# A change to a kernel

A Trainium2 kernel in raw Bass. Each change is traced through the code before it is run; then its result is given, and at the end why.

## The inputs

From the reference program:

~~~python
kernel_name = 'mk_metaformer_d4_conv_nhwc128_r4_2532b5'
~~~

The reference program's inputs, by name, type and shape:

~~~text
x: float32 [1, 128, 128, 32]
L0_conv_ln_in_w: float32 [32]
L0_conv_ln_in_b: float32 [32]
L0_conv_Wga: float32 [32, 32]
L0_conv_bga: float32 [32]
L0_conv_Wla: float32 [32, 32]
L0_conv_bla: float32 [32]
L0_conv_Wgb: float32 [32, 32]
L0_conv_bgb: float32 [32]
L0_conv_Wlb: float32 [32, 32]
L0_conv_blb: float32 [32]
L0_conv_ln_o_w: float32 [32]
L0_conv_ln_o_b: float32 [32]
L0_conv_Wgo: float32 [32, 32]
L0_conv_bgo: float32 [32]
L0_conv_Wlo: float32 [32, 32]
L0_conv_blo: float32 [32]
L0_ffn_gate_w: float32 [16, 32]
L0_ffn_gate_b: float32 [16]
L0_ffn_weight1: float32 [16, 33, 128]
L0_ffn_weight2: float32 [16, 129, 32]
L1_conv_mask: float32 [1, 128, 128]
L1_conv_w_ap: float32 [32, 32]
L1_conv_b_ap: float32 [32]
L1_conv_w_ag: float32 [32, 32]
L1_conv_b_ag: float32 [32]
L1_conv_w_bp: float32 [32, 32]
L1_conv_b_bp: float32 [32]
L1_conv_w_bg: float32 [32, 32]
L1_conv_b_bg: float32 [32]
L1_conv_w_g: float32 [32, 32]
L1_conv_b_g: float32 [32]
L1_conv_w_z: float32 [32, 32]
L1_conv_b_z: float32 [32]
L1_conv_ln_in_w: float32 [32]
L1_conv_ln_in_b: float32 [32]
L1_conv_ln_out_w: float32 [32]
L1_conv_ln_out_b: float32 [32]
L1_ffn_W: float32 [32, 32]
L1_ffn_V: float32 [32, 32]
L1_ffn_gamma: float32 [32]
L1_ffn_beta: float32 [32]
L2_conv_W: float32 [9, 32, 32]
L2_ffn_W: float32 [32, 32]
L2_ffn_V: float32 [32, 32]
L2_ffn_gamma: float32 [32]
L2_ffn_beta: float32 [32]
L3_conv_norm_g: float32 [32]
L3_conv_norm_b: float32 [32]
L3_conv_w1: float32 [32, 64]
L3_conv_b1: float32 [64]
L3_conv_w2: float32 [32, 64]
L3_conv_b2: float32 [64]
L3_conv_wg: float32 [32, 32]
L3_conv_bg: float32 [32]
L3_conv_onorm_g: float32 [32]
L3_conv_onorm_b: float32 [32]
L3_conv_wo: float32 [32, 32]
L3_conv_bo: float32 [32]
L3_ffn_router_w: float32 [32, 8]
L3_ffn_router_b: float32 [8]
L3_ffn_expert_w: float32 [8, 32, 32]
L3_ffn_expert_b: float32 [8, 32]
~~~

## The kernel

This version passes the check below. Parts that the changes do not touch are left out, as marked.

~~~python
from contextlib import ExitStack
import concourse.bass as bass
from concourse import mybir
from concourse.alu_op_type import AluOpType as ALU
F32 = mybir.dt.float32
BF16 = mybir.dt.bfloat16
I32 = mybir.dt.int32
ACT = mybir.ActivationFunctionType
AX = mybir.AxisListType
N = 128
C = 32
G, S = 4, 32
NC = N * C
GC = G * C
BANK = 512
Q = 4
SQ = S // Q
E0, K0, H0 = 16, 8, 128
SEG = N // E0
SEGI = N // SEG
SEGT = SEGI * N
E3 = 8
TAPS = 9
CHUNK = 32
NCH = NC // CHUNK
ROUNDS = 2
GENERAL_ROUNDS = G * NCH - ROUNDS
EPS, EPS_C = 1e-5, 1e-6
TRIS = ("L0", "L1", "L3")
POOL_CONSTS = 13
DVE_CONSTS = 9
PAR_LOADS = 16 * 6
SCAN_COPIES = 36
FAR = 1.0e30
FIXED_TOL = 2.0 ** -22
PAR = {}
# ... lines 37 to 46 left out
NPAR = _at
ROW = {}
# ... lines 49 to 53 left out
NROW = _at
class Stage:
    def __init__(self, name, src, dst, scratch, eps, e2):
        self.name, self.s, self.at = name, {}, {}
        self.src, self.dst, self.scratch = src, dst, scratch
        self.eps, self.e2 = eps, e2
        self.ready = None
        self.wbank = 0
def build(nc, x_d, par_d, row_d, mask_d, w1_d, w2_d, w2l_d, out_d):
    with ExitStack() as ctx:
        def sb(name, shape, dt=F32):
            return ctx.enter_context(nc.sbuf_tensor(name, shape, dt))
        def sem(name):
            return ctx.enter_context(nc.semaphore(name))
        XR = sb("x_rows", [N, NC])
        XC = sb("x_cols", [N, NC])
        Z = sb("z", [N, NC])
        SQR = sb("squares", [N, NC])
        ZT = sb("z_t", [GC, S, N])
        AB = sb("ab", [N, 2 * NC])
        AT = ZT
        GATE = sb("gate", [N, NC])
        SIG = sb("sig", [N, 2, 2 * GC])
        TMP = sb("tmp", [N, 2, 2 * BANK])
# ... lines 78 to 81 left out
        ident = sb("ident", [N, N])
# ... lines 83 to 90 left out
        shift = sb("shift", [N, N])
        eps = sb("eps", [N, 4])
# ... lines 93 to 103 left out
        PSUM = ctx.enter_context(nc.psum_tensor("psum", [N, 8 * BANK], F32))
        def bank(b, cols=BANK, n=1):
            return PSUM[:, b * BANK:b * BANK + (n - 1) * BANK + cols]
        def blocks(t):
            return t[:, 0:NC].rearrange("p (g s c) -> p g s c", g=G, s=S)
        def pcol(name, rows=GC):
            a, n = PAR[name]
            return par[0:rows, a:a + n]
        def prow(name):
            a, n = ROW[name]
            return row[0:1, a:a + n]
# ... lines 115 to 121 left out
        X_LOADED = [[(x_in, 16 * (q + 1))] for q in range(Q)]
        families = {
# ... lines 124 to 126 left out
            "tri": "zt_ps:8 zt:8 proj:32 sig:32 gate_ps:8 gate:8 lin:32 k_ps:8 k_act:4 k_dve:4 kt_ps:8 kt_act:4 kt_dve:4"
                   " o_ps:8 o_sq:8 o_sum:8 o_std:8 o_rstd:8 o_rg:8 o_mul:8 xg:8 xb:8 done:8",
            "turn_x": "ps:8 act:4 dve:4",
            "rec": "w_dve:3 w_pe:1 wx_ps:8 wx:8 bn:4 bnc:2 bn_ps:3 std1:1 bnw:5 step_ps:64 step_y:65 edge_ps:2"
                   " edge:2 chk:3 chk_ps:1 flag:3 y_ps:8 done:8",
        }
        shared = {}
        def stage(name, kinds, own="", src=None, dst=None, scratch=None, eps=0, e2=0.0):
            L = Stage(name, src, dst, scratch, eps, e2)
            for kind in kinds.split():
                if kind not in shared:
                    shared[kind] = [0, {}]
                    for word in families[kind].split():
                        shared[kind][1][word.split(":")[0]] = sem(f"{kind}_{word.split(':')[0]}")
                before, sems = shared[kind]
                shared[kind][0] += 1
                for word in families[kind].split():
                    key, n = word.split(":")
                    L.s[key], L.at[key] = sems[key], before * int(n)
            for key in own.split():
                L.s[key], L.at[key] = sem(f"{name}_{key}"), 0
            return L
        def wait_all(eng, levels):
            for s, v in levels:
                eng.wait_ge(s, v)
        t0 = stage("L0", "norm weights tri", "at_ps at_act at_dve", src=XR, scratch=XC, eps=0, e2=EPS)
        v0 = stage("V0", "turn_x", src=XR, dst=XC)
        f0 = stage("F0", "norm turn", "w_dve lg_ps lg_act pad top cand_ps cand fin mk_ps mk sel exp tot_ps tot w wt_ps"
                   " wt_act wt_dve pool_ps pl plt_ps plt h_ps h o_ps outm_ps outm y_ps done", src=XC, eps=1, e2=0.0)
        t1 = stage("L1", "norm weights tri", "ab", src=XC, scratch=XR, eps=0, e2=EPS)
        r1 = stage("R1", "norm turn rec", "g_ps g_y g_edge_ps g_edge", src=XC, eps=1, e2=0.0)
        v1 = stage("V1", "turn_x", src=XC, dst=XR)
        sc = stage("SC", "norm turn", "pads w_dve w_pool conv row y_ps done", src=XR, eps=2, e2=0.0)
        v2 = stage("V2", "turn_x", src=XR, dst=XC)
        r2 = stage("R2", "norm turn rec", "g_ps g_y g_edge_ps g_edge", src=XC, eps=1, e2=0.0)
        t3 = stage("L3", "norm weights tri", src=XC, scratch=XR, eps=0, e2=EPS)
        f3 = stage("F3", "norm turn", "w_dve w_pe rt_ps rt top diff sg e_ps e_mul e_half e_sum done", src=XC, eps=1, e2=0.0)
        x_done = lambda L: [(L.s["done"], L.at["done"] + S // 4)]
# ... lines 165 to 169 left out
        r1.ready = x_done(t1)
# ... lines 171 to 173 left out
        r2.ready = turned(v2)
        t3.ready = x_done(r2)
        f3.ready = x_done(t3)
        def ln_parts():
            return [stats[:, k, :].rearrange("p (q s g) -> p q s g", q=Q, g=G) for k in range(4)]
        def over_c(t):
            return t.unsqueeze(3).to_broadcast([N, SQ, G, C])
        def by_block(t):
            return t[:, 0:NC].rearrange("p (s g c) -> p s g c", g=G, s=S)
        def ln_dve(dve, L):
            X4 = by_block(L.src) if L is sc else blocks(L.src).rearrange("p g s c -> p s g c")
            Z4, SQ4 = by_block(Z), by_block(SQR)
            SUM, MEAN, SS, RSTD = ln_parts()
            def centre(q):
                wait_all(dve, X_LOADED[q] if L.ready is None else L.ready)
                r = slice(SQ * q, SQ * (q + 1))
                dve.tensor_reduce(SUM[:, q], X4[:, r], AX.X, ALU.add).then_inc(L.s["sum"], 1)
                dve.wait_ge(L.s["sum"], L.at["sum"] + q + 1)
                dve.tensor_scalar(MEAN[:, q], SUM[:, q], 1.0 / C, None, ALU.mult).then_inc(L.s["mean"], 1)
                dve.wait_ge(L.s["mean"], L.at["mean"] + q + 1)
                dve.tensor_tensor(Z4[:, r], X4[:, r], over_c(MEAN[:, q]), ALU.subtract).then_inc(L.s["centred"], 1)
            def variance(q):
                r = slice(SQ * q, SQ * (q + 1))
                dve.wait_ge(L.s["square"], L.at["square"] + q + 1)
                dve.tensor_reduce(SS[:, q], SQ4[:, r], AX.X, ALU.add).then_inc(L.s["sumsq"], 1)
            def inverse(q):
                dve.wait_ge(L.s["std"], L.at["std"] + q + 1)
                dve.reciprocal(RSTD[:, q], SUM[:, q]).then_inc(L.s["rstd"], 1)
# ... lines 202 to 209 left out
        def ln_act(act, L):
            Z4, SQ4 = by_block(Z), by_block(SQR)
            SUM, _, SS, _ = ln_parts()
            def square(q):
                r = slice(SQ * q, SQ * (q + 1))
                act.wait_ge(L.s["centred"], L.at["centred"] + q + 1)
                act.activation(SQ4[:, r], Z4[:, r], ACT.Square).then_inc(L.s["square"], 1)
            def deviation(q):
                act.wait_ge(L.s["sumsq"], L.at["sumsq"] + q + 1)
                act.activation(SUM[:, q], SS[:, q], ACT.Sqrt, bias=eps[:, L.eps:L.eps + 1],
                               scale=(1.0 + L.e2) / C).then_inc(L.s["std"], 1)
            act.wait_ge(const_pool, POOL_CONSTS)
            square(0)
# ... lines 223 to 226 left out
        def ln_pool(pool, L):
            Z4 = by_block(Z)
            RSTD = ln_parts()[3]
            for q in range(Q):
                r = slice(SQ * q, SQ * (q + 1))
                pool.wait_ge(L.s["rstd"], L.at["rstd"] + q + 1)
                pool.wait_ge(L.s["square"], L.at["square"] + q + 1)
                pool.tensor_tensor(Z4[:, r], Z4[:, r], over_c(RSTD[:, q]), ALU.mult).then_inc(L.s["z"], 1)
        def turn_pe(pe, L, b, src, ps="zt_ps", act="zt_act", dve="zt_dve"):
            if b >= 2:
                pe.wait_ge(L.s[dve if b % 2 else act], L.at[dve if b % 2 else act] + b // 2)
            for k in range(4):
                m = pe.transpose(bank(b % 2)[:, k * N:(k + 1) * N], src(4 * b + k), ident[:, :])
            m.then_inc(L.s[ps], 1)
        def turn_copy(eng, L, b, dst, done, ps="zt_ps"):
            eng.wait_ge(L.s[ps], L.at[ps] + b + 1)
            if b % 2:
                eng.tensor_copy(dst, bank(b % 2)).then_inc(L.s[done], 1)
            else:
                eng.activation(dst, bank(b % 2), ACT.Copy).then_inc(L.s[done], 1)
        def block_of(t):
            return lambda s: t[:, s * GC:(s + 1) * GC]
        def turn_z_pe(pe, L):
            for b in range(S // 4):
                pe.wait_ge(L.s["z"], L.at["z"] + b // 2 + 1)
                turn_pe(pe, L, b, block_of(Z))
        def turn_z_act(act, L):
            for b in range(0, S // 4, 2):
                turn_copy(act, L, b, ZT[:, 4 * b:4 * b + 4, :], "zt_act")
        def turn_z_dve(dve, L):
            for b in range(1, S // 4, 2):
                turn_copy(dve, L, b, ZT[:, 4 * b:4 * b + 4, :], "zt_dve")
        def consts_pool(pool):
            pool.memset(ident[:, :], 0.0).then_inc(const_pool, 1)
            pool.wait_ge(const_pool, 1)
            pool.affine_select(out=ident[:, :], in_=ident[:, :], compare_op=ALU.not_equal, fill=1.0, base=0,
                               pattern=[[-1, N]], channel_multiplier=1).then_inc(const_pool, 1)
            pool.memset(shift[:, :], 0.0).then_inc(const_pool, 1)
            pool.wait_ge(const_pool, 3)
            pool.affine_select(out=shift[:, :], in_=shift[:, :], compare_op=ALU.not_equal, fill=1.0, base=C,
                               pattern=[[-1, N]], channel_multiplier=1).then_inc(const_pool, 1)
            for k, v in enumerate((EPS_C * EPS, EPS, EPS_C)):
                pool.memset(eps[:, k:k + 1], v).then_inc(const_pool, 1)
            pool.memset(ones[:, :], 1.0).then_inc(const_pool, 1)
            pool.memset(onesf[:, :], 1.0).then_inc(const_pool, 1)
# ... lines 272 to 274 left out
        def consts_dve(dve):
            dve.wait_ge(const_pool, POOL_CONSTS)
            i3 = ident[:, :]
            dve.tensor_reduce(d32[:, :], i3.rearrange("p (g c) -> p c g", g=G), AX.X, ALU.add).then_inc(const_dve, 1)
            dve.tensor_reduce(m4[:, :], i3.rearrange("p (g c) -> p g c", g=G), AX.X, ALU.add).then_inc(const_dve, 1)
            dve.tensor_reduce(d16[:, :], i3.rearrange("p (s e) -> p e s", e=E0), AX.X, ALU.add).then_inc(const_dve, 1)
            dve.tensor_reduce(m8[:, :], i3.rearrange("p (s e) -> p s e", e=E0), AX.X, ALU.add).then_inc(const_dve, 1)
            dve.wait_ge(const_dve, 4)
            g_c = [N, G, C]
            dve.tensor_scalar(cent[:, :].rearrange("p (g c) -> p g c", g=G), m4[:, :].unsqueeze(2).to_broadcast(g_c),
                              -1.0 / C, None, ALU.mult).then_inc(const_dve, 1)
            dve.wait_ge(const_dve, 5)
            dve.tensor_tensor(cent[:, :], cent[:, :], ident[:, :], ALU.add).then_inc(const_dve, 1)
            dve.tensor_scalar(same32[:, :, :], d32[:, :].unsqueeze(1).to_broadcast(g_c), 1.0 / G, None, ALU.mult)\
                .then_inc(const_dve, 1)
            dve.tensor_copy(same16[:, :, :], d16[:, :].unsqueeze(1).to_broadcast([N, SEG, E0])).then_inc(const_dve, 1)
            dve.tensor_copy(e16[:, :, :], d16[0:E0, :].unsqueeze(1).to_broadcast([E0, SEG, E0])).then_inc(const_dve, 1)
            dve.wait_ge(par_in, PAR_LOADS)
        def split_bias(dve, L, src, n, level):
            sm = L.s["w_dve"]
            level += L.at["w_dve"]
            dve.tensor_copy(part16[:, 0, 0:n], src).then_inc(sm, 1)
            dve.wait_ge(sm, level + 1)
            dve.tensor_tensor(part[:, 0, 0:n], src, part16[:, 0, 0:n], ALU.subtract).then_inc(sm, 1)
            dve.wait_ge(sm, level + 2)
            dve.tensor_copy(part16[:, 1, 0:n], part[:, 0, 0:n]).then_inc(sm, 1)
# ... lines 301 to 305 left out
        TRI_W_END = 16
        def tri_weights_dve(dve, L):
# ... lines 308 to 310 left out
            dve.tensor_scalar(wotmp[:, GC:], pcol(f"{l}_wo"), pcol(f"{l}_low"), None, ALU.mult).then_inc(sm, 1)
            dve.wait_ge(sm, L.at["w_dve"] + 2)
            dve.tensor_tensor(wotmp[:, 0:GC].rearrange("p (g c) -> p g c", g=G),
                              wotmp[:, GC:].unsqueeze(1).to_broadcast([GC, G, C]),
# ... lines 315 to 331 left out
        def tri_weights_pe(pe, L):
            l = L.name
            pe.wait_ge(par_in, PAR_LOADS)
            pe.wait_ge(const_dve, DVE_CONSTS)
            pe.matmul(bank(L.wbank)[0:96, 0:160], pcol(f"{l}_lnb", C).to_broadcast([C, 96]), pcol(f"{l}_w", C),
                      start=True, stop=False)
            pe.matmul(bank(L.wbank)[0:96, 0:160], onesf[:, 0:96], prow(f"{l}_b"), start=False, stop=True)
            pe.matmul(bank(L.wbank)[:, 160:192], pcol(f"{l}_lob", C).to_broadcast([C, N]), pcol(f"{l}_wo", C),
                      start=True, stop=False)
            pe.matmul(bank(L.wbank)[:, 160:192], onesf[:, :], prow(f"{l}_bo"), start=False, stop=True)
            pe.wait_ge(L.s["w_dve"], L.at["w_dve"] + 3)
            pe.matmul(bank(L.wbank)[:, 192:320], cent[:, :], wotmp[:, 0:GC], start=True, stop=True).then_inc(L.s["w_pe"], 1)
        LIN = BANK // 2
        KB = [2, 3, 4, 5]
        GB = [6, 7]
# ... lines 347 to 393 left out
            def out_project(b):
                pe.wait_ge(L.s["kt_dve" if b % 2 else "kt_act"], L.at["kt_dve" if b % 2 else "kt_act"] + b // 2 + 1)
                if b >= 3:
                    pe.wait_ge(L.s["o_mul"], L.at["o_mul"] + b - 2)
                for k in range(4):
                    m = pe.matmul(PSUM[:, (2 + 2 * (b % 3)) * BANK + k * 2 * GC:(2 + 2 * (b % 3)) * BANK + (k + 1) * 2 * GC],
                                  ZT[:, 4 * b + k, :], wo[l][:, :, :], start=True, stop=True)
                m.then_inc(L.s["o_ps"], 1)
# ... lines 402 to 408 left out
        def o_bank(b):
            o = (2 + 2 * (b % 3)) * BANK
            return PSUM[:, o:o + 2 * BANK].rearrange("p (s w f) -> p s w f", s=4, w=2)
        def k_copy(eng, L, b):
            eng.wait_ge(L.s["k_ps"], L.at["k_ps"] + b + 1)
            out = Z[:, :].rearrange("p (s g c) -> p c g s", g=G, c=C)[:, 4 * b:4 * b + 4]
            src = bank(KB[b % 4]).rearrange("p (c g s) -> p c g s", c=4, g=G)
            if b % 2:
                eng.tensor_copy(out, src).then_inc(L.s["k_dve"], 1)
            else:
                eng.activation(out, src, ACT.Copy).then_inc(L.s["k_act"], 1)
        def tri_act(act, L):
            def zt_copy(b):
                act.wait_ge(L.s["zt_ps"], L.at["zt_ps"] + b + 1)
                act.activation(ZT[:, 4 * b:4 * b + 4, :], bank(b % 2), ACT.Copy).then_inc(L.s["zt"], 1)
# ... lines 424 to 440 left out
            def out_square(b):
                act.wait_ge(L.s["o_ps"], L.at["o_ps"] + b + 1)
                act.activation(SQR[:, b * BANK:(b + 1) * BANK].rearrange("p (s f) -> p s f", s=4),
                               o_bank(b)[:, :, 1, :], ACT.Square).then_inc(L.s["o_sq"], 1)
            def out_deviation(b):
                act.wait_ge(L.s["o_sum"], L.at["o_sum"] + b + 1)
                act.activation(stats[:, 0, 16 * b:16 * b + 16], stats[:, 2, 16 * b:16 * b + 16], ACT.Sqrt,
                               bias=eps[:, 1:2], scale=1.0 / C).then_inc(L.s["o_std"], 1)
# ... lines 449 to 473 left out
            def out_sum(b):
                dve.wait_ge(L.s["o_sq"], L.at["o_sq"] + b + 1)
                dve.tensor_reduce(stats[:, 2, 16 * b:16 * b + 16],
                                  SQR[:, b * BANK:(b + 1) * BANK].rearrange("p (n c) -> p n c", c=C), AX.X, ALU.add)\
                    .then_inc(L.s["o_sum"], 1)
# ... lines 479 to 499 left out
        def tri_pool(pool, L):
            X4 = blocks(L.src)
            XB = L.scratch
# ... lines 503 to 530 left out
        def turn_x_pe(pe, V):
            src = V.src[:, :].rearrange("p (n c) -> p c n", c=C)
            wait_all(pe, V.ready)
            for b in range(C // 4):
                if b >= 4:
                    pe.wait_ge(V.s["dve" if b % 2 else "act"], V.at["dve" if b % 2 else "act"] + b // 2 - 1)
                for k in range(4):
                    m = pe.transpose(bank(b % 4)[:, k * N:(k + 1) * N], src[:, 4 * b + k, :], ident[:, :])
                m.then_inc(V.s["ps"], 1)
        def turn_x_copy(eng, V, odd):
            dst = V.dst[:, :].rearrange("p (n c) -> p c n", c=C)
            for b in range(odd, C // 4, 2):
                eng.wait_ge(V.s["ps"], V.at["ps"] + b + 1)
                src = bank(b % 4).rearrange("p (c n) -> p c n", c=4)
                if odd:
                    eng.tensor_copy(dst[:, 4 * b:4 * b + 4, :], src).then_inc(V.s["dve"], 1)
                else:
                    eng.activation(dst[:, 4 * b:4 * b + 4, :], src, ACT.Copy).then_inc(V.s["act"], 1)
        LOG = AB[:, 0:SEGT + K0]
        REPL = AB[:, SEGT + K0:2 * (SEGT + K0)]
        PROB = SQR[:, 0:SEGT]
        WGT = SQR[:, SEGT:2 * SEGT]
        WT = GATE[:, 0:SEGI * N].rearrange("p (i f) -> p i f", i=SEGI)
        PM = TMP[:, 0, 0:SEG * C].rearrange("p (s c) -> p s c", s=SEG)
# ... lines 555 to 564 left out
        def f0_weights_dve(dve):
            v = gw[:, :, :].rearrange("p q (b r e) -> p q b r e", b=G, r=2)
            for q in range(2):
                dve.tensor_tensor(v[:, q, :, q, :], pcol("gate").unsqueeze(1).to_broadcast([GC, G, E0]),
                                  m4[:, :].unsqueeze(2).to_broadcast([GC, G, E0]), ALU.mult).then_inc(f0.s["w_dve"], 1)
        def f0_pe(pe):
            L = f0
# ... lines 572 to 616 left out
            pe.wait_ge(L.s["plt"], L.at["plt"] + 2)
            pe.matmul(bank(6)[:, 0:C], o2[:, :, :], ident[0:C, 0:C], start=True, stop=True).then_inc(L.s["outm_ps"], 1)
            pe.wait_ge(L.s["outm"], L.at["outm"] + 1)
            for b in range(SEGI // 2):
# ... lines 621 to 627 left out
        def f0_act(act):
            L = f0
# ... lines 630 to 642 left out
        def f0_pool(pool):
            pool.memset(LOG[:, SEGT:], -FAR).then_inc(f0.s["pad"], 1)
            pool.wait_ge(f0.s["pad"], 1)
            pool.memset(hid[C:C + 1, 0, :], 1.0).then_inc(f0.s["pad"], 1)
            pool.wait_ge(f0.s["pad"], 2)
        def f0_dve(dve):
            L = f0
            turn_z_dve(dve, L)
            dve.wait_ge(L.s["lg_act"], L.at["lg_act"] + 4)
            dve.wait_ge(L.s["pad"], L.at["pad"] + 2)
            dve.max(top[:, 0, :], LOG[:, 0:SEGT]).then_inc(L.s["top"], 1)
            dve.wait_ge(L.s["cand_ps"], L.at["cand_ps"] + 1)
            nk = SEG * K0
            dve.tensor_copy(cand[:, 0, 0:nk], bank(6)[0:E0, 0:nk]).then_inc(L.s["cand"], 1)
            dve.wait_ge(L.s["cand"], L.at["cand"] + 1)
            dve.max(cand[:, 1, 0:K0], cand[:, 0, 0:nk]).then_inc(L.s["fin"], 1)
            dve.wait_ge(L.s["fin"], L.at["fin"] + 1)
            dve.match_replace(out=cand[:, 2, 0:nk], in_to_replace=cand[:, 1, 0:K0], in_values=cand[:, 0, 0:nk],
# ... lines 661 to 669 left out
            dve.wait_ge(L.s["mk"], L.at["mk"] + 2)
            dve.tensor_reduce(top[:, 1, :], seg.rearrange("p s k -> p k s"), AX.X, ALU.add).then_inc(L.s["sel"], 1)
            dve.wait_ge(L.s["sel"], L.at["sel"] + 1)
            dve.tensor_tensor(top[:, 2, :], top[:, 1, :], top[:, 0, :], ALU.mult).then_inc(L.s["sel"], 1)
# ... lines 674 to 694 left out
            dve.wait_ge(L.s["pl"], L.at["pl"] + 1)
            dve.tensor_reduce(pool32[:, :], PM.rearrange("p s c -> p c s"), AX.X, ALU.add).then_inc(L.s["pl"], 1)
            dve.wait_ge(L.s["plt_ps"], L.at["plt_ps"] + 1)
            dve.tensor_copy(hid[0:C, 0, :], bank(3)[0:C, 0:E0]).then_inc(L.s["plt"], 1)
# ... lines 699 to 712 left out
        Y = AB[:, 0:NC + 1]
        starts = Y[:, 0:NC:CHUNK]
        old = sb("old", [GC, 2, NCH])
        bns = sb("bns", [GC, 8, 6])
        mv = sb("mv", [GC, 12])
        flag_f = sb("flag_f", [1, 2])
        flag_i = sb("flag_i", [1, 1], I32)
        wbn = sb("wbn", [GC, GC])
        wbnt = sb("wbnt", [GC, GC])
        rec_w = {}
        for L in (r1, r2):
            rec_w[L.name] = {k: sb(f"{L.name}_{k}", [GC, GC]) for k in ("wbd", "wraw", "vt")}
            rec_w[L.name] |= {"wbn": wbn, "wbnt": wbnt}
        def rec_weights_dve(dve, L):
            W = rec_w[L.name]
            for name, key in (("W", "wbd"), ("VT", "vt")):
                dve.tensor_tensor(W[key][:, :].rearrange("p (g c) -> p g c", g=G),
                                  pcol(f"{L.name}_{name}").unsqueeze(1).to_broadcast([GC, G, C]),
                                  m4[:, :].unsqueeze(2).to_broadcast([GC, G, C]), ALU.mult).then_inc(L.s["w_dve"], 1)
            dve.wait_ge(L.s["w_pe"], L.at["w_pe"] + 1)
            dve.tensor_copy(W["wraw"][:, :], bank(L.wbank, GC)).then_inc(L.s["w_dve"], 1)
        def rec_weights_pe(pe, L):
            pe.wait_ge(L.s["w_dve"], L.at["w_dve"] + 1)
            pe.transpose(bank(L.wbank, GC), rec_w[L.name]["wbd"][:, :], ident[:, :]).then_inc(L.s["w_pe"], 1)
        ztk = ZT[:, :, :].rearrange("p s f -> p (s f)")
        def rec_step(pe, L, off, b):
            W = rec_w[L.name]
            return (pe.matmul(bank(b, NCH), W["wbnt"][:, :], ztk[:, bass.ds(off, NCH, CHUNK)], start=True, stop=False),
                    lambda: pe.matmul(bank(b, NCH), W["vt"][:, :], Y[:, bass.ds(off, NCH, CHUNK)], start=False, stop=True))
        def rec_pe(pe, L):
            W = rec_w[L.name]
            turn_z_pe(pe, L)
            for b in range(8):
                pe.wait_ge(L.s["zt_dve" if b % 2 else "zt_act"], L.at["zt_dve" if b % 2 else "zt_act"] + b // 2 + 1)
                if b == 0:
                    pe.wait_ge(L.s["w_dve"], L.at["w_dve"] + 3)
                if b >= 4:
                    pe.wait_ge(L.s["wx"], L.at["wx"] + b - 3)
                pe.matmul(bank(2 + b % 4), W["wraw"][:, :], ZT[:, 4 * b:4 * b + 4, :], start=True, stop=True)\
                    .then_inc(L.s["wx_ps"], 1)
            same = same32[:, :, :]
            pe.wait_ge(L.s["bn"], L.at["bn"] + 1)
            pe.matmul(bank(6)[:, 0:1], same, mv[:, 0:1], start=True, stop=True).then_inc(L.s["bn_ps"], 1)
            pe.wait_ge(L.s["bn"], L.at["bn"] + 4)
            pe.matmul(bank(7)[:, 0:1], same, mv[:, 4:5], start=True, stop=True).then_inc(L.s["bn_ps"], 1)
            pe.wait_ge(L.s["bnw"], L.at["bnw"] + 4)
            pe.transpose(bank(6)[:, 0:GC], W["wbn"][:, :], ident[:, :]).then_inc(L.s["bn_ps"], 1)
            pe.wait_ge(L.s["bnw"], L.at["bnw"] + 5)
            for r in range(ROUNDS):
                if r >= 1:
                    pe.wait_ge(L.s["step_y"], L.at["step_y"] + r * CHUNK + 1)
                    pe.matmul(bank(2, 1), shift[:, :], Y[:, NC:NC + 1], start=True, stop=True)\
                        .then_inc(L.s["edge_ps"], 1)
                    pe.wait_ge(L.s["edge"], L.at["edge"] + 2 * r)
                with pe.Fori(0, CHUNK // 2) as pair:
                    s = pair * 2
                    for h in range(2):
                        _, recur = rec_step(pe, L, s + h, h)
                        pe.wait_ge(L.s["step_y"], s + (L.at["step_y"] + r * CHUNK + h + 1))
                        recur().then_inc(L.s["step_ps"], 1)
            pe.wait_ge(L.s["step_y"], L.at["step_y"] + ROUNDS * CHUNK + 1)
            pe.matmul(bank(2, 1), shift[:, :], Y[:, NC:NC + 1], start=True, stop=True).then_inc(L.s["edge_ps"], 1)
            pe.wait_ge(L.s["chk"], L.at["chk"] + 3)
            pe.transpose(bank(3)[0:1, 0:GC], mv[:, 10:11], ident[:, :]).then_inc(L.s["chk_ps"], 1)
            pe.wait_ge(L.s["flag"], L.at["flag"] + 3)
            differs = pe.value_load(flag_i[0:1, 0:1], min_val=0, max_val=1)
            with pe.If(differs != 0):
                with pe.Fori(0, GENERAL_ROUNDS) as r:
                    pe.wait_ge(L.s["g_y"], L.at["g_y"] + r * CHUNK + 1)
                    pe.matmul(bank(2, 1), shift[:, :], Y[:, NC:NC + 1], start=True, stop=True)\
                        .then_inc(L.s["g_edge_ps"], 1)
                    with pe.Fori(0, CHUNK // 2) as pair:
                        s = pair * 2
                        for h in range(2):
                            if h == 0:
                                pe.wait_ge(L.s["g_edge"], L.at["g_edge"] + r + 1)
                            _, recur = rec_step(pe, L, s + h, h)
                            pe.wait_ge(L.s["g_y"], L.at["g_y"] + r * CHUNK + s + (h + 1))
                            recur().then_inc(L.s["g_ps"], 1)
                pe.wait_ge(L.s["g_y"], L.at["g_y"] + GENERAL_ROUNDS * CHUNK + 1)
            for b in range(S // 4):
                if b >= 4:
                    pe.wait_ge(L.s["done"], L.at["done"] + b - 3)
                for k in range(4):
                    s = 4 * b + k
                    m = pe.transpose(bank(4 + b % 4)[:, k * N:(k + 1) * N], Y[:, 1 + s * N:1 + (s + 1) * N], ident[:, :])
                m.then_inc(L.s["y_ps"], 1)
        def rec_act(act, L):
            turn_z_act(act, L)
            act.wait_ge(L.s["bnc"], L.at["bnc"] + 1)
            act.activation(mv[:, 6:7], mv[:, 5:6], ACT.Sqrt, bias=eps[:, 1:2]).then_inc(L.s["std1"], 1)
            act.wait_ge(L.s["bnw"], L.at["bnw"] + 3)
            bias = mv[:, 9:10]
            for r in range(ROUNDS):
                with act.Fori(0, CHUNK // 2) as pair:
                    s = pair * 2
                    for h in range(2):
                        act.wait_ge(L.s["step_ps"], L.at["step_ps"] + s + (r * CHUNK + h + 1))
                        act.activation(Y[:, bass.ds(s + (h + 1), NCH, CHUNK)], bank(h, NCH), ACT.Sigmoid, bias=bias)\
                            .then_inc(L.s["step_y"], 1)
            act.wait_ge(L.s["flag"], L.at["flag"] + 3)
            differs = act.value_load(flag_i[0:1, 0:1], min_val=0, max_val=1)
            with act.If(differs != 0):
                with act.Fori(0, GENERAL_ROUNDS) as r:
                    with act.Fori(0, CHUNK // 2) as pair:
                        s = pair * 2
                        for h in range(2):
                            act.wait_ge(L.s["g_ps"], L.at["g_ps"] + r * CHUNK + s + (h + 1))
                            act.activation(Y[:, bass.ds(s + (h + 1), NCH, CHUNK)], bank(h, NCH), ACT.Sigmoid, bias=bias)\
                                .then_inc(L.s["g_y"], 1)
        def rec_pool(pool, L):
            pool.wait_ge(L.s["z"], L.at["z"] + Q)
            pool.memset(starts, 0.0).then_inc(L.s["step_y"], 1)
        def rec_dve(dve, L):
            W = rec_w[L.name]
            turn_z_dve(dve, L)
            for b in range(8):
                dve.wait_ge(L.s["wx_ps"], L.at["wx_ps"] + b + 1)
                dve.bn_stats(bns[:, b, :], bank(2 + b % 4)).then_inc(L.s["wx"], 1)
            dve.wait_ge(L.s["wx"], L.at["wx"] + 8)
            dve.bn_aggr(mv[:, 0:2], bns[:, :, :].rearrange("p b k -> p (b k)")).then_inc(L.s["bn"], 1)
            dve.wait_ge(L.s["bn_ps"], L.at["bn_ps"] + 1)
            dve.wait_ge(L.s["bn"], L.at["bn"] + 1)
            dve.tensor_tensor(mv[:, 2:3], mv[:, 0:1], bank(6, 1), ALU.subtract).then_inc(L.s["bn"], 1)
            dve.wait_ge(L.s["bn"], L.at["bn"] + 2)
            dve.tensor_tensor(mv[:, 3:4], mv[:, 2:3], mv[:, 2:3], ALU.mult).then_inc(L.s["bn"], 1)
            dve.wait_ge(L.s["bn"], L.at["bn"] + 3)
            dve.tensor_tensor(mv[:, 4:5], mv[:, 3:4], mv[:, 1:2], ALU.add).then_inc(L.s["bn"], 1)
            dve.wait_ge(L.s["bn_ps"], L.at["bn_ps"] + 2)
            dve.tensor_copy(mv[:, 5:6], bank(7, 1)).then_inc(L.s["bnc"], 1)
            dve.wait_ge(L.s["std1"], L.at["std1"] + 1)
            dve.reciprocal(mv[:, 7:8], mv[:, 6:7]).then_inc(L.s["bnw"], 1)
            dve.wait_ge(L.s["bnw"], L.at["bnw"] + 1)
            dve.tensor_tensor(mv[:, 8:9], mv[:, 7:8], pcol(f"{L.name}_gamma"), ALU.mult).then_inc(L.s["bnw"], 1)
            dve.wait_ge(L.s["bnw"], L.at["bnw"] + 2)
            dve.tensor_tensor(mv[:, 11:12], bank(6, 1), mv[:, 8:9], ALU.mult).then_inc(L.s["bnc"], 1)
            dve.wait_ge(L.s["bnc"], L.at["bnc"] + 2)
            dve.tensor_tensor(mv[:, 9:10], pcol(f"{L.name}_beta"), mv[:, 11:12], ALU.subtract).then_inc(L.s["bnw"], 1)
            dve.tensor_scalar(W["wbn"][:, :], W["wbd"][:, :], mv[:, 8:9], None, ALU.mult).then_inc(L.s["bnw"], 1)
            dve.wait_ge(L.s["bn_ps"], L.at["bn_ps"] + 3)
            dve.tensor_copy(W["wbnt"][:, :], bank(6, GC)).then_inc(L.s["bnw"], 1)
            for r in range(1, ROUNDS):
                dve.wait_ge(L.s["edge_ps"], L.at["edge_ps"] + r)
                dve.tensor_copy(Y[:, 0:1], bank(2, 1)).then_inc(L.s["edge"], 1)
                dve.wait_ge(L.s["edge"], L.at["edge"] + 2 * r - 1)
                dve.tensor_copy(old[:, 0, :], starts).then_inc(L.s["edge"], 1)
            dve.wait_ge(L.s["edge_ps"], L.at["edge_ps"] + ROUNDS)
            dve.tensor_copy(Y[:, 0:1], bank(2, 1)).then_inc(L.s["chk"], 1)
            dve.wait_ge(L.s["chk"], L.at["chk"] + 1)
            dve.tensor_tensor(old[:, 1, :], old[:, 0, :], starts, ALU.subtract).then_inc(L.s["chk"], 1)
            dve.wait_ge(L.s["chk"], L.at["chk"] + 2)
            dve.tensor_reduce(mv[:, 10:11], old[:, 1, :], AX.X, ALU.max, apply_absolute_value=True)\
                .then_inc(L.s["chk"], 1)
            dve.wait_ge(L.s["chk_ps"], L.at["chk_ps"] + 1)
            dve.tensor_reduce(flag_f[:, 0:1], bank(3)[0:1, 0:GC], AX.X, ALU.max).then_inc(L.s["flag"], 1)
            dve.wait_ge(L.s["flag"], L.at["flag"] + 1)
            dve.tensor_scalar(flag_f[:, 1:2], flag_f[:, 0:1], FIXED_TOL, None, ALU.is_gt).then_inc(L.s["flag"], 1)
            dve.wait_ge(L.s["flag"], L.at["flag"] + 2)
            dve.tensor_copy(flag_i[:, :], flag_f[:, 1:2]).then_inc(L.s["flag"], 1)
            dve.engine_nop().then_inc(L.s["g_y"], 1)
            dve.wait_ge(L.s["flag"], L.at["flag"] + 3)
            differs = dve.value_load(flag_i[0:1, 0:1], min_val=0, max_val=1)
            with dve.If(differs != 0):
                with dve.Fori(0, GENERAL_ROUNDS) as r:
                    dve.wait_ge(L.s["g_edge_ps"], L.at["g_edge_ps"] + r + 1)
                    dve.tensor_copy(Y[:, 0:1], bank(2, 1)).then_inc(L.s["g_edge"], 1)
            X4 = blocks(XC)
            for b in range(S // 4):
                dve.wait_ge(L.s["y_ps"], L.at["y_ps"] + b + 1)
                x = X4[:, :, 4 * b:4 * b + 4, :].rearrange("p g s c -> p s g c")
                dve.tensor_tensor(x, x, bank(4 + b % 4).rearrange("p (s g c) -> p s g c", s=4, g=G), ALU.add)\
                    .then_inc(L.s["done"], 1)
        NB = N // G
        ROWB = NB + 2
        SCN = AB[:, 0:N * ROWB].rearrange("p (i n) -> p i n", i=N)
        toep = sb("toep", [GC, 3, G, C])
        def scan_weights_pool(pool):
            pool.memset(toep[:, :, :, :], 0.0).then_inc(sc.s["w_dve"], 1)
            pool.wait_ge(sc.s["w_dve"], sc.at["w_dve"] + 1)
            pool.wait_ge(par_in, PAR_LOADS)
            a = PAR["conv"][0]
# ... lines 894 to 902 left out
        def scan_pool(pool):
            pool.wait_ge(sc.s["z"], sc.at["z"] + Q)
            pool.memset(SCN[:, :, 0:ROWB:ROWB - 1], 0.0).then_inc(sc.s["pads"], 1)
        def scan_pe(pe):
            L = sc
# ... lines 908 to 914 left out
            def step(i, k):
                base = i * ROWB
                flat = AB[:, 0:N * ROWB]
                for b in range(3):
                    m = pe.matmul(bank(2 + k, NB), toep[:, b, :, :], flat[:, bass.ds(base + b, NB)],
                                  start=(b == 0), stop=(b == 2))
                m.then_inc(L.s["conv"], 1)
# ... lines 922 to 936 left out
        def scan_copy(eng, b, done):
            turn_copy(eng, sc, b, SCN[:, :, 1 + 4 * b:5 + 4 * b].rearrange("p i n -> p n i"), done)
        def scan_act(act):
            for b in range(0, NB // 4, 2):
                scan_copy(act, b, "zt_act")
        def scan_dve(dve):
            L = sc
# ... lines 944 to 948 left out
            def row_step(i, k):
                r = flat[:, bass.ds(i * ROWB + 1, NB)]
                dve.scalar_tensor_tensor(out=r, in0=bank(2 + k, NB), scalar=0.0, in1=r, op0=ALU.max, op1=ALU.add)\
                    .then_inc(L.s["row"], 1)
# ... lines 953 to 968 left out
        NE = N * E3
        RT = [AB[:, k * NE:(k + 1) * NE].rearrange("p (n e) -> p n e", e=E3) for k in range(8)]
        M1, M2, R1M, R2M, DIF, W1S, W2S = (SQR[:, k * N:(k + 1) * N] for k in range(7))
        HALF = Z[:, 0:2 * BANK].rearrange("p (h f) -> p h f", h=2)
        F3_W = 14
        def f3_weights_pool(pool):
            for e in range(E3):
                pool.memset(rank[:, e:e + 1], float(E3 - e)).then_inc(f3.s["w_pe"], 1)
            pool.memset(b3r[:, :, :], 0.0).then_inc(f3.s["w_pe"], 1)
            pool.memset(b3e[:, :, :, :], 0.0).then_inc(f3.s["w_pe"], 1)
        def f3_weights_dve(dve):
            L = f3
# ... lines 981 to 988 left out
            split_bias(dve, L, bank(L.wbank)[0:96, 0:n], n, 2)
            dve.wait_ge(L.s["w_pe"], L.at["w_pe"] + E3 + 2)
            for k in range(3):
                r = slice(32 * k, 32 * k + 1)
# ... lines 993 to 996 left out
        def f3_weights_pe(pe):
            n = E3 + E3 * C
            a = ROW["router_b"][0]
            pe.matmul(bank(f3.wbank)[0:96, 0:n], onesf[:, 0:96], row[0:1, a:a + n], start=True, stop=True)\
                .then_inc(f3.s["rt_ps"], 1)
        def f3_pe(pe):
            L = f3
            turn_z_pe(pe, L)
            pe.wait_ge(L.s["w_dve"], L.at["w_dve"] + 13)
            pe.wait_ge(L.s["zt_act"], L.at["zt_act"] + 4)
            pe.wait_ge(L.s["zt_dve"], L.at["zt_dve"] + 4)
# ... lines 1008 to 1025 left out
        def f3_act(act):
            L = f3
            turn_z_act(act, L)
            act.wait_ge(L.s["rt_ps"], L.at["rt_ps"] + 2)
            act.activation(RT[0].rearrange("p n e -> p (n e)"), bank(2, n=2), ACT.Copy).then_inc(L.s["rt"], 1)
            act.wait_ge(L.s["diff"], L.at["diff"] + 1)
            act.activation(W1S, DIF, ACT.Sigmoid).then_inc(L.s["sg"], 1)
            act.activation(W2S, DIF, ACT.Sigmoid, scale=-1.0).then_inc(L.s["sg"], 1)
        def f3_dve(dve):
            L = f3
# ... lines 1036 to 1038 left out
            def then(ins):
                n[0] += 1
                ins.then_inc(sm, 1)
                dve.wait_ge(sm, n[0])
            def per_e(t):
                return t.unsqueeze(2).to_broadcast([N, N, E3])
            ranks = rank[:, :].unsqueeze(1).to_broadcast([N, N, E3])
            dve.wait_ge(L.s["rt"], L.at["rt"] + 1)
            def choose(logits, m, rm, hot):
                then(dve.tensor_reduce(m, logits, AX.X, ALU.max))
                then(dve.tensor_tensor(hot, logits, per_e(m), ALU.is_equal))
                then(dve.tensor_tensor(hot, hot, ranks, ALU.mult))
                then(dve.tensor_reduce(rm, hot, AX.X, ALU.max))
                then(dve.tensor_tensor(hot, hot, per_e(rm), ALU.is_equal))
# ... lines 1053 to 1061 left out
            def weigh(s):
                dve.wait_ge(L.s["e_ps"], L.at["e_ps"] + s + 1)
                if s >= 2:
                    dve.wait_ge(L.s["e_half"], L.at["e_half"] + s - 1)
                o = (2 + 2 * (s % 3)) * BANK
                dve.tensor_tensor(TMP[:, s % 2, :].rearrange("p (e g c) -> p e g c", e=E3, g=G),
                                  PSUM[:, o:o + 2 * BANK].rearrange("p (e g c) -> p e g c", e=E3, g=G),
                                  wts[:, s].unsqueeze(3).to_broadcast([N, E3, G, C]), ALU.mult).then_inc(L.s["e_mul"], 1)
            def total(s):
                dve.wait_ge(L.s["e_half"], L.at["e_half"] + s + 1)
                dve.tensor_reduce(GATE[:, s * GC:(s + 1) * GC],
                                  HALF[:, s % 2, :].rearrange("p (e f) -> p f e", e=E3 // 2), AX.X, ALU.add)\
                    .then_inc(L.s["e_sum"], 1)
# ... lines 1075 to 1079 left out
        def f3_pool(pool):
            L = f3
# ... lines 1082 to 1095 left out
        for L, b in ((t0, 2), (t1, 3), (t3, 4), (f3, 5), (r1, 6), (r2, 7)):
# ... lines 1097 to 1208 left out
def packed(inputs, np):
    def col(a, rows=N):
        a = np.asarray(a).reshape(-1, 1)
        return np.tile(a, (rows // a.shape[0], 1))
    def mat(a):
        return np.tile(np.asarray(a), (G, 1))
# ... lines 1215 to 1243 left out
def kernel(**inputs):
# ... lines 1245 to 1249 left out
    for name, a in packed(inputs, _np).items():
        a = _np.ascontiguousarray(a)
        arrays[f"in_{name}_dram"] = a
        args.append(nc.dram_tensor(f"in_{name}_dram", a.shape, mybir.dt.from_np(a.dtype), kind="ExternalInput").ap())
    out = nc.dram_tensor("out_0_dram", (N, N, C), F32, kind="ExternalOutput").ap()
# ... lines 1255 to 1258 left out
~~~

## The check

Each version is built for the chip and then run in the instruction-level simulator with its race detector on. The run must end, and the outputs must be finite and agree with the reference within bounds. A version can fail by a data race, a semaphore race, a deadlock, NaN or inf, wrong values, a read of memory that it has not written, or a refusal by the build. The simulator fills memory that was never written with NaN and refuses most reads of bytes that still belong to an earlier tile.

## Change 1, to the kernel above

~~~diff
--- before.py
+++ after.py
@@ -21,10 +21,17 @@
 SEGT = SEGI * N
 E3 = 8
 TAPS = 9
-CHUNK = 32
+CHUNK = 16
+WARM = 12
+ROUNDS = ((CHUNK - WARM, WARM, 0), (0, CHUNK, WARM))
+STEPS = WARM + CHUNK
+STREAMS = 2
 NCH = NC // CHUNK
-ROUNDS = 2
-GENERAL_ROUNDS = G * NCH - ROUNDS
+NS = NCH // STREAMS
+ROWCH = N // CHUNK
+ROWS_S = ROWCH // STREAMS
+GENERAL_ROUNDS = G * NCH - 1
+GENERAL_SCANS = ROWCH - 1
 EPS, EPS_C = 1e-5, 1e-6
 TRIS = ("L0", "L1", "L3")
 POOL_CONSTS = 13
@@ -127,7 +134,7 @@
             "tri": "zt_ps:8 zt:8 proj:32 sig:32 gate_ps:8 gate:8 lin:32 k_ps:8 k_act:4 k_dve:4 kt_ps:8 kt_act:4 kt_dve:4"
                    " o_ps:8 o_sq:8 o_sum:8 o_std:8 o_rstd:8 o_rg:8 o_mul:8 xg:8 xb:8 done:8",
             "turn_x": "ps:8 act:4 dve:4",
-            "rec": "w_dve:3 w_pe:1 wx_ps:8 wx:8 bn:4 bnc:2 bn_ps:3 std1:1 bnw:5 step_ps:64 step_y:65 edge_ps:2"
+            "rec": "w_dve:3 w_pe:1 wx_ps:8 wx:8 bn:4 bnc:2 bn_ps:3 std1:1 bnw:5 step_ps:56 step_y0:29 step_y1:29 edge_ps:2"
                    " edge:2 chk:3 chk_ps:1 flag:3 y_ps:8 done:8",
         }
         shared = {}
@@ -154,11 +161,11 @@
         f0 = stage("F0", "norm turn", "w_dve lg_ps lg_act pad top cand_ps cand fin mk_ps mk sel exp tot_ps tot w wt_ps"
                    " wt_act wt_dve pool_ps pl plt_ps plt h_ps h o_ps outm_ps outm y_ps done", src=XC, eps=1, e2=0.0)
         t1 = stage("L1", "norm weights tri", "ab", src=XC, scratch=XR, eps=0, e2=EPS)
-        r1 = stage("R1", "norm turn rec", "g_ps g_y g_edge_ps g_edge", src=XC, eps=1, e2=0.0)
+        r1 = stage("R1", "norm turn rec", "g_ps g_y0 g_y1 g_edge_ps g_edge", src=XC, eps=1, e2=0.0)
         v1 = stage("V1", "turn_x", src=XC, dst=XR)
         sc = stage("SC", "norm turn", "pads w_dve w_pool conv row y_ps done", src=XR, eps=2, e2=0.0)
         v2 = stage("V2", "turn_x", src=XR, dst=XC)
-        r2 = stage("R2", "norm turn rec", "g_ps g_y g_edge_ps g_edge", src=XC, eps=1, e2=0.0)
+        r2 = stage("R2", "norm turn rec", "g_ps g_y0 g_y1 g_edge_ps g_edge", src=XC, eps=1, e2=0.0)
         t3 = stage("L3", "norm weights tri", src=XC, scratch=XR, eps=0, e2=EPS)
         f3 = stage("F3", "norm turn", "w_dve w_pe rt_ps rt top diff sg e_ps e_mul e_half e_sum done", src=XC, eps=1, e2=0.0)
         x_done = lambda L: [(L.s["done"], L.at["done"] + S // 4)]
@@ -735,10 +742,12 @@
             pe.wait_ge(L.s["w_dve"], L.at["w_dve"] + 1)
             pe.transpose(bank(L.wbank, GC), rec_w[L.name]["wbd"][:, :], ident[:, :]).then_inc(L.s["w_pe"], 1)
         ztk = ZT[:, :, :].rearrange("p s f -> p (s f)")
-        def rec_step(pe, L, off, b):
-            W = rec_w[L.name]
-            return (pe.matmul(bank(b, NCH), W["wbnt"][:, :], ztk[:, bass.ds(off, NCH, CHUNK)], start=True, stop=False),
-                    lambda: pe.matmul(bank(b, NCH), W["vt"][:, :], Y[:, bass.ds(off, NCH, CHUNK)], start=False, stop=True))
+        def chunks(t, off, h):
+            return t[:, bass.ds(off + h * NS * CHUNK, NS, CHUNK)]
+        def rec_step(pe, L, off, k, h):
+            W, o = rec_w[L.name], bank(2 * h + k, NS)
+            return (pe.matmul(o, W["wbnt"][:, :], chunks(ztk, off, h), start=True, stop=False),
+                    lambda: pe.matmul(o, W["vt"][:, :], chunks(Y, off, h), start=False, stop=True))
         def rec_pe(pe, L):
             W = rec_w[L.name]
             turn_z_pe(pe, L)
@@ -758,38 +767,42 @@
             pe.wait_ge(L.s["bnw"], L.at["bnw"] + 4)
             pe.transpose(bank(6)[:, 0:GC], W["wbn"][:, :], ident[:, :]).then_inc(L.s["bn_ps"], 1)
             pe.wait_ge(L.s["bnw"], L.at["bnw"] + 5)
-            for r in range(ROUNDS):
+            for r, (first, steps, before) in enumerate(ROUNDS):
                 if r >= 1:
-                    pe.wait_ge(L.s["step_y"], L.at["step_y"] + r * CHUNK + 1)
-                    pe.matmul(bank(2, 1), shift[:, :], Y[:, NC:NC + 1], start=True, stop=True)\
+                    for h in range(STREAMS):
+                        pe.wait_ge(L.s[f"step_y{h}"], L.at[f"step_y{h}"] + before + 1)
+                    pe.matmul(bank(4, 1), shift[:, :], Y[:, NC:NC + 1], start=True, stop=True)\
                         .then_inc(L.s["edge_ps"], 1)
                     pe.wait_ge(L.s["edge"], L.at["edge"] + 2 * r)
-                with pe.Fori(0, CHUNK // 2) as pair:
-                    s = pair * 2
-                    for h in range(2):
-                        _, recur = rec_step(pe, L, s + h, h)
-                        pe.wait_ge(L.s["step_y"], s + (L.at["step_y"] + r * CHUNK + h + 1))
-                        recur().then_inc(L.s["step_ps"], 1)
-            pe.wait_ge(L.s["step_y"], L.at["step_y"] + ROUNDS * CHUNK + 1)
-            pe.matmul(bank(2, 1), shift[:, :], Y[:, NC:NC + 1], start=True, stop=True).then_inc(L.s["edge_ps"], 1)
+                with pe.Fori(0, steps // 2) as pair:
+                    for k in range(2):
+                        for h in range(STREAMS):
+                            _, recur = rec_step(pe, L, pair * 2 + (first + k), k, h)
+                            pe.wait_ge(L.s[f"step_y{h}"], pair * 2 + (L.at[f"step_y{h}"] + before + k + 1))
+                            recur().then_inc(L.s["step_ps"], 1)
+            for h in range(STREAMS):
+                pe.wait_ge(L.s[f"step_y{h}"], L.at[f"step_y{h}"] + STEPS + 1)
+            pe.matmul(bank(4, 1), shift[:, :], Y[:, NC:NC + 1], start=True, stop=True).then_inc(L.s["edge_ps"], 1)
             pe.wait_ge(L.s["chk"], L.at["chk"] + 3)
-            pe.transpose(bank(3)[0:1, 0:GC], mv[:, 10:11], ident[:, :]).then_inc(L.s["chk_ps"], 1)
+            pe.transpose(bank(5)[0:1, 0:GC], mv[:, 10:11], ident[:, :]).then_inc(L.s["chk_ps"], 1)
             pe.wait_ge(L.s["flag"], L.at["flag"] + 3)
             differs = pe.value_load(flag_i[0:1, 0:1], min_val=0, max_val=1)
             with pe.If(differs != 0):
                 with pe.Fori(0, GENERAL_ROUNDS) as r:
-                    pe.wait_ge(L.s["g_y"], L.at["g_y"] + r * CHUNK + 1)
-                    pe.matmul(bank(2, 1), shift[:, :], Y[:, NC:NC + 1], start=True, stop=True)\
+                    for h in range(STREAMS):
+                        pe.wait_ge(L.s[f"g_y{h}"], r * CHUNK + (L.at[f"g_y{h}"] + 1))
+                    pe.matmul(bank(4, 1), shift[:, :], Y[:, NC:NC + 1], start=True, stop=True)\
                         .then_inc(L.s["g_edge_ps"], 1)
                     with pe.Fori(0, CHUNK // 2) as pair:
-                        s = pair * 2
-                        for h in range(2):
-                            if h == 0:
-                                pe.wait_ge(L.s["g_edge"], L.at["g_edge"] + r + 1)
-                            _, recur = rec_step(pe, L, s + h, h)
-                            pe.wait_ge(L.s["g_y"], L.at["g_y"] + r * CHUNK + s + (h + 1))
-                            recur().then_inc(L.s["g_ps"], 1)
-                pe.wait_ge(L.s["g_y"], L.at["g_y"] + GENERAL_ROUNDS * CHUNK + 1)
+                        for k in range(2):
+                            for h in range(STREAMS):
+                                if k == h == 0:
+                                    pe.wait_ge(L.s["g_edge"], L.at["g_edge"] + r + 1)
+                                _, recur = rec_step(pe, L, pair * 2 + k, k, h)
+                                pe.wait_ge(L.s[f"g_y{h}"], r * CHUNK + pair * 2 + (L.at[f"g_y{h}"] + k + 1))
+                                recur().then_inc(L.s["g_ps"], 1)
+                for h in range(STREAMS):
+                    pe.wait_ge(L.s[f"g_y{h}"], L.at[f"g_y{h}"] + GENERAL_ROUNDS * CHUNK + 1)
             for b in range(S // 4):
                 if b >= 4:
                     pe.wait_ge(L.s["done"], L.at["done"] + b - 3)
@@ -803,26 +816,27 @@
             act.activation(mv[:, 6:7], mv[:, 5:6], ACT.Sqrt, bias=eps[:, 1:2]).then_inc(L.s["std1"], 1)
             act.wait_ge(L.s["bnw"], L.at["bnw"] + 3)
             bias = mv[:, 9:10]
-            for r in range(ROUNDS):
-                with act.Fori(0, CHUNK // 2) as pair:
-                    s = pair * 2
-                    for h in range(2):
-                        act.wait_ge(L.s["step_ps"], L.at["step_ps"] + s + (r * CHUNK + h + 1))
-                        act.activation(Y[:, bass.ds(s + (h + 1), NCH, CHUNK)], bank(h, NCH), ACT.Sigmoid, bias=bias)\
-                            .then_inc(L.s["step_y"], 1)
+            for first, steps, before in ROUNDS:
+                with act.Fori(0, steps // 2) as pair:
+                    for k in range(2):
+                        for h in range(STREAMS):
+                            act.wait_ge(L.s["step_ps"], pair * 4 + (L.at["step_ps"] + 2 * (before + k) + h + 1))
+                            act.activation(chunks(Y, pair * 2 + (first + k + 1), h), bank(2 * h + k, NS), ACT.Sigmoid,
+                                           bias=bias).then_inc(L.s[f"step_y{h}"], 1)
             act.wait_ge(L.s["flag"], L.at["flag"] + 3)
             differs = act.value_load(flag_i[0:1, 0:1], min_val=0, max_val=1)
             with act.If(differs != 0):
                 with act.Fori(0, GENERAL_ROUNDS) as r:
                     with act.Fori(0, CHUNK // 2) as pair:
-                        s = pair * 2
-                        for h in range(2):
-                            act.wait_ge(L.s["g_ps"], L.at["g_ps"] + r * CHUNK + s + (h + 1))
-                            act.activation(Y[:, bass.ds(s + (h + 1), NCH, CHUNK)], bank(h, NCH), ACT.Sigmoid, bias=bias)\
-                                .then_inc(L.s["g_y"], 1)
+                        for k in range(2):
+                            for h in range(STREAMS):
+                                act.wait_ge(L.s["g_ps"], r * (2 * CHUNK) + pair * 4 + (L.at["g_ps"] + 2 * k + h + 1))
+                                act.activation(chunks(Y, pair * 2 + (k + 1), h), bank(2 * h + k, NS), ACT.Sigmoid,
+                                               bias=bias).then_inc(L.s[f"g_y{h}"], 1)
         def rec_pool(pool, L):
             pool.wait_ge(L.s["z"], L.at["z"] + Q)
-            pool.memset(starts, 0.0).then_inc(L.s["step_y"], 1)
+            for h in range(STREAMS):
+                pool.memset(chunks(Y, CHUNK - WARM, h), 0.0).then_inc(L.s[f"step_y{h}"], 1)
         def rec_dve(dve, L):
             W = rec_w[L.name]
             turn_z_dve(dve, L)
@@ -851,31 +865,31 @@
             dve.tensor_scalar(W["wbn"][:, :], W["wbd"][:, :], mv[:, 8:9], None, ALU.mult).then_inc(L.s["bnw"], 1)
             dve.wait_ge(L.s["bn_ps"], L.at["bn_ps"] + 3)
             dve.tensor_copy(W["wbnt"][:, :], bank(6, GC)).then_inc(L.s["bnw"], 1)
-            for r in range(1, ROUNDS):
-                dve.wait_ge(L.s["edge_ps"], L.at["edge_ps"] + r)
-                dve.tensor_copy(Y[:, 0:1], bank(2, 1)).then_inc(L.s["edge"], 1)
-                dve.wait_ge(L.s["edge"], L.at["edge"] + 2 * r - 1)
-                dve.tensor_copy(old[:, 0, :], starts).then_inc(L.s["edge"], 1)
-            dve.wait_ge(L.s["edge_ps"], L.at["edge_ps"] + ROUNDS)
-            dve.tensor_copy(Y[:, 0:1], bank(2, 1)).then_inc(L.s["chk"], 1)
+            dve.wait_ge(L.s["edge_ps"], L.at["edge_ps"] + 1)
+            dve.tensor_copy(Y[:, 0:1], bank(4, 1)).then_inc(L.s["edge"], 1)
+            dve.wait_ge(L.s["edge"], L.at["edge"] + 1)
+            dve.tensor_copy(old[:, 0, :], starts).then_inc(L.s["edge"], 1)
+            dve.wait_ge(L.s["edge_ps"], L.at["edge_ps"] + 2)
+            dve.tensor_copy(Y[:, 0:1], bank(4, 1)).then_inc(L.s["chk"], 1)
             dve.wait_ge(L.s["chk"], L.at["chk"] + 1)
             dve.tensor_tensor(old[:, 1, :], old[:, 0, :], starts, ALU.subtract).then_inc(L.s["chk"], 1)
             dve.wait_ge(L.s["chk"], L.at["chk"] + 2)
             dve.tensor_reduce(mv[:, 10:11], old[:, 1, :], AX.X, ALU.max, apply_absolute_value=True)\
                 .then_inc(L.s["chk"], 1)
             dve.wait_ge(L.s["chk_ps"], L.at["chk_ps"] + 1)
-            dve.tensor_reduce(flag_f[:, 0:1], bank(3)[0:1, 0:GC], AX.X, ALU.max).then_inc(L.s["flag"], 1)
+            dve.tensor_reduce(flag_f[:, 0:1], bank(5)[0:1, 0:GC], AX.X, ALU.max).then_inc(L.s["flag"], 1)
             dve.wait_ge(L.s["flag"], L.at["flag"] + 1)
             dve.tensor_scalar(flag_f[:, 1:2], flag_f[:, 0:1], FIXED_TOL, None, ALU.is_gt).then_inc(L.s["flag"], 1)
             dve.wait_ge(L.s["flag"], L.at["flag"] + 2)
             dve.tensor_copy(flag_i[:, :], flag_f[:, 1:2]).then_inc(L.s["flag"], 1)
-            dve.engine_nop().then_inc(L.s["g_y"], 1)
+            for h in range(STREAMS):
+                dve.engine_nop().then_inc(L.s[f"g_y{h}"], 1)
             dve.wait_ge(L.s["flag"], L.at["flag"] + 3)
             differs = dve.value_load(flag_i[0:1, 0:1], min_val=0, max_val=1)
             with dve.If(differs != 0):
                 with dve.Fori(0, GENERAL_ROUNDS) as r:
                     dve.wait_ge(L.s["g_edge_ps"], L.at["g_edge_ps"] + r + 1)
-                    dve.tensor_copy(Y[:, 0:1], bank(2, 1)).then_inc(L.s["g_edge"], 1)
+                    dve.tensor_copy(Y[:, 0:1], bank(4, 1)).then_inc(L.s["g_edge"], 1)
             X4 = blocks(XC)
             for b in range(S // 4):
                 dve.wait_ge(L.s["y_ps"], L.at["y_ps"] + b + 1)
~~~

### Trace

1. Hunks in order.
   - Constants: `CHUNK` 32→16, `WARM = 12`, `ROUNDS = ((4,12,0),(0,16,12))`, `STEPS` 28, `STREAMS` 2, `NCH` 256, `NS` 128, `GENERAL_ROUNDS` 1023. Three scan constants (`ROWCH`, `ROWS_S`, `GENERAL_SCANS`) have no use in the diff.
   - Semaphores: `step_ps:56`, `step_y0:29`, `step_y1:29`; `g_y0`, `g_y1` in both rec stages.
   - `chunks` and `rec_step`: strided columns of `Y`/`ZT`, PSUM banks 0 to 3.
   - `rec_pe`: two streams; edge in bank 4, check in bank 5.
   - `rec_act`: activations over 128 columns per stream.
   - `rec_pool`: memset at offset 4 per stream instead of `starts`.
   - `rec_dve`: edge copies from bank 4, flag from bank 5, two `engine_nop`s.

2. Column bounds. `chunks(t, off, h)` names `off + 2048*h + 16*j`, j = 0..127. PE's largest offset is 4+2·5+1 = 15 in round 0 and 15 in round 1, so its last column is 15+2048+2032 = 4095, inside `ztk` (4096 wide). ACT's largest is 16, giving 4096, the last column of `Y` (4097 wide). The memset's last is 4+2048+2032 = 4084. The elements stay in bounds.

3. Who writes each column before its first read? Round 0 reads column 4 of each chunk first, written by `pool.memset(chunks(Y, CHUNK - WARM, h), 0.0)`. ACT then writes offsets 5..16, each read one step later. Offset 16 is the next chunk's start, so after 12 steps columns 16, 32, ..., 4096 are written; stream 0 supplies column 2048 and stream 1 supplies 4096. Column 0 is no longer zeroed. Is it read unwritten? The first reader of `starts` is `dve.tensor_copy(old[:, 0, :], starts)`, which follows `dve.tensor_copy(Y[:, 0:1], bank(4, 1))` and a wait for `edge` at 1. The shift matmul reads only column 4096. Offsets 1..3 are first read in round 1, after that round writes them. No unwritten read remains here.

4. `step_y` values, from base 0. The memset makes 1; ACT's step t makes t+2. PE at step t waits `pair*2 + before + k + 1` = t+1.
   - t=0: 1, the memset.
   - t=1: 2, ACT step 0.
   - t=11: 12.
   - Round 1 start: both streams waited at `before + 1` = 13, which is all of round 0.
   - t=27: 28; the end waits `STEPS + 1` = 29 on both.
   
   That matches 29 per stage, so R2 starts from 29. Pool increments again only after R2's `z`, which depends on the earlier stages' completion.

5. `step_ps` values. PE's order is k outer, h inner, so increment number is 2t+h+1. ACT waits `pair*4 + 2*(before + k) + h + 1`, the same number: t=0 gives 1 and 2; t=12 gives 25 and 26; t=27 gives 55 and 56. No circular wait: PE's step t needs ACT's t-1 of the same stream, already signalled by earlier PE work.

6. Does the early matmul, issued before the `step_y` wait, overwrite a bank ACT is reading? Step t writes bank 2h+k, last used by the same stream at t-2. At t-1 PE waited `step_yh` ≥ t, which is ACT's t-2 done. So bank 0 at t=2 is free because t=1 waited for 2. Round 0 has 12 steps, an even number, so parity continues, and both streams are drained between rounds anyway.

   The two streams' accumulation groups are open together, but in different banks. The Trainium skill's PSUM page says `first_mm` clears the whole bank's bits over the written quadrants; separate banks keep one stream's start from clearing the other's.

7. Banks 2 to 5 earlier held `wx` products. `bnw` at 5 precedes the steps and follows the DVE's `wait_ge(L.s["wx"], ... + 8)`, so the `bn_stats` reads are over. Banks 0 and 1 served the turns; PE waited `zt_act` and `zt_dve` to 4. Bank 4: edge 1 is read by DVE, PE waits `edge` 2, and the second shift matmul comes after round 1. DVE's second read precedes `flag` 3, which PE waits for before the `y_ps` transposes reuse bank 4. Bank 5's read also precedes `flag` 3.

8. Could streams race at column 2048? Stream 1 reads it at t=12. Its round 0 writer is ACT stream 0, t=11, and PE waits `step_y0` ≥ 13 before round 1. The next writer is ACT stream 0 at t=27, whose `step_ps` wait of 55 covers PE's t=12 increment; the TensorE page says matmuls complete in program order. DVE's `old` copy reads 2048 before `edge` 2, which PE waits for before round 1. All three accesses are ordered.

9. The check: `old` is [128,2,256], matching `starts` at step 16. Edge counts stay two `edge_ps`, two `edge`, three `chk`, in agreement with the family. `old` grows from 1024 to 2048 bytes per partition, a small growth; the hidden allocations prevent a total.

10. General branch. The nops set `g_y0` and `g_y1` to 1. Round r first waits both at 16r+1; step s waits 16r+s+1; ACT's `g_ps` wait is 32r+2s+h+1. Last trip: r=1022, `g_y` ends at 16369 and `g_ps` at 32736. `g_edge` r+1 is waited before the first matmul that reads `Y` column 0, and DVE writes it only after `g_edge_ps`, after both streams finished the previous round. There are 4·256 = 1024 chunks; one full round plus 1023 propagates a start through all of them, so the result is right if the branch is taken. Whether a semaphore holds 32736 the Trainium skill does not say.

11. Is twelve warm steps enough for values? Round 1 starts from the warm estimates and runs 16 more steps. The flag compares starts after 12 steps with those after the full round at 2⁻²², so poor convergence leads to the general branch, not to accepted wrong values. Sigmoid's slope is at most 1/4; a modest `VT` norm shrinks 0.5 below 2⁻²² in 12 steps. The weights are not shown, so a long general run is the residual risk.

12. Partly hidden bodies such as `scan_pe` and `scan_dve` may use changed constants; nothing printed shows it. `chunks` keeps a register offset with constant step, and every operand remains SBUF for PE input and PSUM for PE output; Pool touches only SBUF.

13. Forecast: no fault found. The riskiest access is shared column 2048 across streams, closed by the loop waiting both `step_y{h}` at `before + 1`; the remaining uncertainty is convergence and run length. The version is expected to pass.

Verdict before the run: it passes the check (chance of passing: 84 in 100).

### Result

The version passed the check.

## Why change 1 passed

A near version failed with a semaphore race:

~~~text
SemaphoreRace: Activation (I-1090) increments semaphore 189:rec_step_y from 2 to 3 and is not ordered after PE (I-4285)'s wait for it >= 2, which can be met by Pool (I-390) (incremented it to 2) and also by this update: on hardware the wait may pass after either.
~~~

From that version to this one (the hunks that bear on the fault; 5 others are left out):

~~~diff
--- before.py
+++ after.py
@@ -135,5 +135,5 @@
                    " o_ps:8 o_sq:8 o_sum:8 o_std:8 o_rstd:8 o_rg:8 o_mul:8 xg:8 xb:8 done:8",
             "turn_x": "ps:8 act:4 dve:4",
-            "rec": "w_dve:3 w_pe:1 wx_ps:8 wx:8 bn:4 bnc:2 bn_ps:3 std1:1 bnw:5 step_ps:56 step_y:58 edge_ps:2"
+            "rec": "w_dve:3 w_pe:1 wx_ps:8 wx:8 bn:4 bnc:2 bn_ps:3 std1:1 bnw:5 step_ps:56 step_y0:29 step_y1:29 edge_ps:2"
                    " edge:2 chk:3 chk_ps:1 flag:3 y_ps:8 done:8",
         }
@@ -778,7 +779,8 @@
                         for h in range(STREAMS):
                             _, recur = rec_step(pe, L, pair * 2 + (first + k), k, h)
-                            pe.wait_ge(L.s["step_y"], pair * 4 + (L.at["step_y"] + 2 * (before + k) + h + 1))
+                            pe.wait_ge(L.s[f"step_y{h}"], pair * 2 + (L.at[f"step_y{h}"] + before + k + 1))
                             recur().then_inc(L.s["step_ps"], 1)
-            pe.wait_ge(L.s["step_y"], L.at["step_y"] + 2 * STEPS + 2)
+            for h in range(STREAMS):
+                pe.wait_ge(L.s[f"step_y{h}"], L.at[f"step_y{h}"] + STEPS + 1)
             pe.matmul(bank(4, 1), shift[:, :], Y[:, NC:NC + 1], start=True, stop=True).then_inc(L.s["edge_ps"], 1)
             pe.wait_ge(L.s["chk"], L.at["chk"] + 3)
@@ -819,5 +823,5 @@
                             act.wait_ge(L.s["step_ps"], pair * 4 + (L.at["step_ps"] + 2 * (before + k) + h + 1))
                             act.activation(chunks(Y, pair * 2 + (first + k + 1), h), bank(2 * h + k, NS), ACT.Sigmoid,
-                                           bias=bias).then_inc(L.s["step_y"], 1)
+                                           bias=bias).then_inc(L.s[f"step_y{h}"], 1)
             act.wait_ge(L.s["flag"], L.at["flag"] + 3)
             differs = act.value_load(flag_i[0:1, 0:1], min_val=0, max_val=1)
@@ -829,9 +833,9 @@
                                 act.wait_ge(L.s["g_ps"], r * (2 * CHUNK) + pair * 4 + (L.at["g_ps"] + 2 * k + h + 1))
                                 act.activation(chunks(Y, pair * 2 + (k + 1), h), bank(2 * h + k, NS), ACT.Sigmoid,
-                                               bias=bias).then_inc(L.s["g_y"], 1)
+                                               bias=bias).then_inc(L.s[f"g_y{h}"], 1)
         def rec_pool(pool, L):
             pool.wait_ge(L.s["z"], L.at["z"] + Q)
             for h in range(STREAMS):
-                pool.memset(chunks(Y, CHUNK - WARM, h), 0.0).then_inc(L.s["step_y"], 1)
+                pool.memset(chunks(Y, CHUNK - WARM, h), 0.0).then_inc(L.s[f"step_y{h}"], 1)
         def rec_dve(dve, L):
             W = rec_w[L.name]
~~~

The likeliest break was the first trip of the `step_y` handshake, where Pool and ACT both increment what PE waits for. From base 0, each stream waits for 1 at t=0, and only that stream's memset can supply it. ACT's increment in that stream needs `step_ps`, which PE raises only after that wait. Later, ACT step t makes t+2, after PE's wait for t+1.

The near version used one `step_y`. Pool's memsets made 1 and 2, and PE's t=0 waits were for 1 (h=0) and 2 (h=1). After PE passed the first, ACT could finish its h=0 activation and increment before PE passed the second. The message names exactly this: Activation (I-1090) is not ordered after PE (I-4285)'s wait for >= 2, which Pool (I-390) or ACT can meet. Had ACT met it, PE could have read stream 1's start columns before their memset (not run).

`chunks(Y, CHUNK - WARM, h)` shows why it matters for data.

On a chip. No chip run of this version is shown, and a pass in the simulator leaves that open.

The trace in hindsight. The forecast was right. Step 4 decided it: "t=0: 1, the memset", per stream; its counts 13, 28 and 29 recount correctly.

One sentence of step 6 is false: "The two streams' accumulation groups are open together". PE issues the `start=True` matmul, waits, then issues `recur()` with `stop=True` before the next stream's `rec_step`, so groups follow one another. Step 1 is slightly wrong too: `ROWCH` is used in the diff, to form `ROWS_S` and `GENERAL_SCANS`.

Step 11's convergence estimate rests on weights not printed. Step 9's space and semaphore totals and step 12's scan bodies rest on left-out lines; the pass settles that the build accepted them and that values agreed in the simulator. Whether the general branch ran is not shown, so 32736 stays open.

To carry over. When one step chain is split into interleaved streams, check for every wait which increments, from any engine, could bring the semaphore to that value, especially at the seeded first step; a count shared by two streams and two incrementing engines can match while still being a race.
